# A change to a kernel

A Trainium2 kernel in raw Bass. Each change is traced through the code before it is run; then its result is given, and at the end why.

## The inputs

The reference program's inputs, by name, type and shape:

~~~text
x: float32 [4, 256, 256]
itok_BxS_13_99985: int32 [4, 256]
ctx_2048: float32 [4, 256, 256]
L0_ffn_gate_w: float32 [8, 256]
L0_ffn_w1: float32 [8, 176, 256]
L0_ffn_w2: float32 [8, 256, 176]
L0_ffn_w3: float32 [8, 176, 256]
L0_ffn_sw1: float32 [352, 256]
L0_ffn_sw2: float32 [256, 352]
L0_ffn_sw3: float32 [352, 256]
~~~

## The kernel

This version passes the check below. Parts that the changes do not touch are left out, as marked.

~~~python
from contextlib import ExitStack
import concourse.bass as bass
from concourse import mybir
P = 128
T, D = 1024, 256
KD = D // P
HALVES = 2
TH = T // HALVES
TT = TH // P
EA = 4
FA = 256
IDS_PER_EXPERT = 12500 // EA
EB, IB = 8, 176
SHARED = 2 * IB
SHARED_TILES = -(-SHARED // P)
SHARED_COLS = 2 * KD * P + D
FB = -(-IB // P)
UPC = 2 * IB
EXPERT_COLS = KD * UPC + FB * D
BLOCKS = SHARED_TILES + EB
EPS = 1e-5
E_FLOAT = 2.718281828459045
TOP = 2
# ... lines 24 to 51 stand in the diff
U32 = mybir.dt.uint32
BF16 = mybir.dt.bfloat16
ALU = mybir.AluOpType
ACT = mybir.ActivationFunctionType
AX_X = mybir.AxisListType.X
def build(nc, x, tok, ctx_t, gate_t, w_shared, w_expert, consts, slot_rows, result_rows, out):
    x_tiles = x.rearrange("(t p) d -> p t d", p=P)
    out_tiles = out.rearrange("(t p) d -> p t d", p=P)
    with ExitStack() as ctx:
        def sb(name, shape, dt=F32):
            return ctx.enter_context(nc.sbuf_tensor(name, shape, dt))
        def bank(name):
            return ctx.enter_context(nc.psum_tensor(name, [P, 512], F32))
# ... lines 65 to 71 stand in the diff
        for cols in (P, P, TT * EB, EB * EB, EB * EB, TILES, TOP * HALVES * TT):
            views.append(cst[:, at:at + cols])
            at += cols
# ... lines 75 to 78 left out
        row_no = row_no.rearrange("p (r t) -> p r t", r=TOP)
        before_b = sb("before_b", [P, P], BF16)
        ones_b = sb("ones_b", [P, P], BF16)
        scratch = sb("scratch", [P, TT * TOP * ROW])
        c_raw = scratch[:, 0:EA * KD * D].rearrange("p (e n) -> p e n", e=EA)
# ... lines 84 to 90 stand in the diff
        we_hi = sb("we_hi", [P, EB, EXPERT_COLS], F32R)
        we_lo = sb("we_lo", [P, EB, EXPERT_COLS], F32R)
        g_raw = sb("g_raw", [P, KD, EB])
        g_hl = sb("g_hl", [P, KD, 2 * EB], F32R)
        stat = sb("stat", [P, TT, 6])
        mv = sb("mv", [P, TT, 2])
        var_eps = sb("var_eps", [P, TT])
        rstd = sb("rstd", [P, TT])
# ... lines 99 to 112 stand in the diff
        lexp = sb("lexp", [P, HALVES, TT, EB])
        lsum = sb("lsum", [P, TT])
        lrec = sb("lrec", [P, TT])
        top_w = sb("top_w", [P, TT, 8])
        top_i = sb("top_i", [P, TT, 8], U32)
        top_if = sb("top_if", [P, TT, TOP])
        hit = sb("hit", [P, HALVES, TOP, TT * EB])
        chosen = sb("chosen", [P, HALVES * TT, EB], BF16)
        product = sb("product", [P, TOP, TT * EB])
        picked_e = sb("picked_e", [P, TOP, TT])
        weight = sb("weight", [P, HALVES, TOP, TT])
# ... lines 124 to 130 left out
        all_0 = sb("all_0", [P, 1])
        place = sb("place", [P, TT, EB])
# ... lines 133 to 139 stand in the diff
        slot_in = [tm[:, :, :].rearrange("p a n -> p (a n)")[:, ROW * a:ROW * a + ROW] for a in range(3)]
        slot_in += [sg[:, a, IB:IB + ROW] for a in range(2)]
        act_s = sg[:, :, 0:IB]
        hid_s = hb[:, :, 0:FB * P]
        result_row = sb("result_row", [P, TILES], U32)
        slot_out = hn
        slot_hi, slot_lo, hidt_hi, hidt_lo = (
            [v[:, k, D * a:D * a + D] for a in range(2)] for v in (ht_hi[0], ht_lo[0]) for k in range(KD))
        res = [scratch[:, 0:HALVES * TT * D].rearrange("p (t d) -> p t d", d=D),
               w_raw[:, :, :].rearrange("p a n -> p (a n)")[:, 0:HALVES * TT * D].rearrange("p (t d) -> p t d", d=D)]
# ... lines 150 to 156 stand in the diff
        emptied = sem("emptied")
# ... lines 158 to 164 stand in the diff
        doubled = sem("doubled")
        stats, moments, vars_ready = sem("stats"), sem("moments"), sem("vars_ready")
# ... lines 167 to 173 stand in the diff
        up_a = sem("up_a")
        up_b = sem("up_b")
        masked = sem("masked")
        silus, hiddens = sem("silus"), sem("hiddens")
        hid_his = sem("hid_his")
        hid_los_v, hid_los_p = sem("hid_los_v"), sem("hid_los_p")
        downs = sem("downs")
        gated, counted = sem("gated"), sem("counted")
        link_done = sem("link_done")
        shifted, exps = sem("shifted"), sem("exps")
        chosens, slots_ready, marked = sem("chosens"), sem("slots_ready"), sem("marked")
        experts_ready = sem("experts_ready")
        weight_link, weights_ready = sem("weight_link"), sem("weights_ready")
        shared_added = sem("shared_added")
# ... lines 188 to 193 left out
        combined = sem("combined")
# ... lines 195 to 202 left out
        def block_cols(b):
            return SHARED_COLS if b < SHARED_TILES else EXPERT_COLS
        def block_hi(b):
            return ws_hi[:, b, :] if b < SHARED_TILES else we_hi[:, b - SHARED_TILES, :]
        def block_lo(b):
            return ws_lo[:, b, :] if b < SHARED_TILES else we_lo[:, b - SHARED_TILES, :]
        def block_split(eng, b):
            if b < POOL_BLOCKS:
                eng.wait_ge(w_los_pool, b + 1)
            else:
                eng.wait_ge(w_los_dve, b - POOL_BLOCKS + 1)
        def pair(i):
            return xt[:, 2 * i:2 * i + 2, :].rearrange("p t d -> p (t d)")
        def hidden_split(eng, n):
            if n in VECTOR_LO:
                eng.wait_ge(hid_los_v, VECTOR_LO.index(n) + 1)
            else:
# ... lines 220 to 229 stand in the diff
            for e in range(1, EA):
# ... lines 231 to 249 stand in the diff
                    sp.wait_ge(slot_turned, i - SLOT_INS + 1)
# ... lines 251 to 287 stand in the diff
                if n >= 1:
                    pool.wait_ge(normed, TT * n)
                pool.tensor_tensor(rstd[:, :], var_eps[:, :], power[:, :], ALU.pow).then_inc(rstds, 1)
            def exponent(h, t):
# ... lines 292 to 298 stand in the diff
            def scatter_rows(h):
                if h == 0:
                    pool.wait_ge(emptied, 16 * -(-TILES // EMPTIED))
                pool.wait_ge(slots_ready, h + 1)
                pool.wait_ge(marked, h + 1)
                for c in range(TOP):
# ... lines 305 to 308 left out
                    for t in range(TT):
                        pool.indirect_dma_start(slot_rows, bass.IndirectOffsetOnAxis(slot[:, h, c, t:t + 1], 0),
                                                rows[:, c, t, :], None).then_inc(rows_out, 16)
                        if (h, c, t) == RSQRT_3:
                            rsqrt(3)
            def scatter_results(i):
                pool.wait_ge(slot_done, i + 1)
                pool.indirect_dma_start(result_rows, bass.IndirectOffsetOnAxis(result_row[:, i:i + 1], 0),
                                        slot_out[:, i % SLOT_OUTS, :], None, bounds_check=TOP * T - 1,
                                        oob_is_err=False).then_inc(results_out[i % SLOT_OUTS], 16)
            rsqrt(0)
            for e in range(EA):
# ... lines 321 to 336 stand in the diff
            scatter_rows(0)
            for b in range(POOL_BLOCKS_A, POOL_BLOCKS):
                weights_lo(b)
            scatter_rows(1)
            for i in range(TILES):
# ... lines 342 to 345 left out
        def _(act):
            act.dma_start(xt[:, 2:4, :], x_tiles[:, 2:4, :]).then_inc(x_in[1], 16)
            act.dma_start(cst[:, :], consts).then_inc(cst_in, 16)
            act.dma_start(g_raw[:, :, :], gate_t).then_inc(g_in, 16)
            nc.scalar.preload_act_table(ACT.Silu)
            def ctx_hi(e):
                act.wait_ge(c_in[e], 16)
                act.activation(c_hi[:, e, :], c_raw[:, e, :], ACT.Copy).then_inc(c_his, 1)
            def turn_hi(n, k, src):
# ... lines 355 to 360 stand in the diff
                    act.activation(rows[:, 1, :, 0:D], rows[:, 0, :, 0:D], ACT.Copy).then_inc(doubled, 1)
                    return
                act.wait_ge(rows_out, 16 * TOP * TT)
                for c in range(TOP):
                    act.activation(rows[:, c, :, 0:D], hn[:, :, :], ACT.Copy).then_inc(doubled, 1)
# ... lines 366 to 370 left out
            act.wait_ge(cst_in, 16)
            act.activation(before_b[:, :], before_f, ACT.Copy).then_inc(before_ready, 1)
            for n in range(STEPS):
                if n < B0:
                    act.wait_ge(masked, n + 1)
                    src = tm[:, n % 2, :]
                else:
                    act.wait_ge(up_a, n + 1)
                    src = work[0][:, :]
# ... lines 380 to 402 stand in the diff
                    double(1)
            def split_hi(dst, src, done):
                act.activation(dst, src[:, 0:D], ACT.Copy).then_inc(done, 1)
# ... lines 406 to 410 left out
            def slot_gate(i):
# ... lines 412 to 414 left out
                act.activation(act_s[:, i % 2, :], work[i % 2][:, 0:IB], ACT.Silu).then_inc(slot_silu, 1)
# ... lines 416 to 420 left out
            def slot_store(i):
                act.wait_ge(slot_down, i + 1)
                if i >= SLOT_OUTS:
                    act.wait_ge(results_out[i % SLOT_OUTS], 16 * (i // SLOT_OUTS))
                act.activation(slot_out[:, i % SLOT_OUTS, :], acc[2 + i % 2][:, 0:D], ACT.Copy).then_inc(slot_done, 1)
            slot_copy(0)
            slot_copy(1)
            for i in range(TILES + 2):
                if i < TILES:
                    slot_gate(i)
                if 1 <= i < TILES + 1:
                    hid_copy(i - 1)
                if i + 2 < TILES:
# ... lines 434 to 439 stand in the diff
                h = n % 2
                if n < 2:
                    dve.wait_ge(x_in[2 * h + b], 16)
                else:
                    dve.wait_ge(downs, TILES_A * (h + 1))
                    rows = xt[:, TT * h + 2 * b:TT * h + 2 * b + 2, :].rearrange("p t d -> p (t d)")
                    dve.tensor_tensor(rows, acc[2 * h + b][:, :], rows, ALU.add).then_inc(resid, 1)
                    dve.wait_ge(resid, 2 * h + b + 1)
                for t in range(2 * b, 2 * b + 2):
                    dve.bn_stats(stat[:, t, :], xt[:, TT * h + t, :]).then_inc(stats, 1)
                for t in range(2 * b, 2 * b + 2):
                    dve.wait_ge(stats, TT * n + t + 1)
                    dve.bn_aggr(mv[:, t, :], stat[:, t, :]).then_inc(moments, 1)
                if b == 1:
                    dve.wait_ge(moments, TT * (n + 1))
                    dve.tensor_scalar(var_eps[:, :], mv[:, :, 1], EPS, None, ALU.add).then_inc(vars_ready, 1)
            def norm_apply(n, b):
                h = n % 2
# ... lines 458 to 463 stand in the diff
                    dst = hn[:, t, :] if n != 2 else rows[:, 0, t, 0:D]
                    dve.tensor_scalar(dst, xt[:, TT * h + t, :], mv[:, t, 0:1], rstd[:, t:t + 1],
                                      ALU.subtract, ALU.mult).then_inc(normed, 1)
            def mark_rows(h):
                if h == 0:
                    dve.wait_ge(cst_in, 16)
                else:
                    dve.wait_ge(rows_out, 16 * TOP * TT)
                dve.tensor_copy(rows[:, :, :, D:ROW].bitcast(U32),
                                row_no[:, :, TT * h:TT * h + TT].unsqueeze(3)).then_inc(marked, 1)
            def turn_lo(n, k, src):
                s, h = n // 2, n % 2
                dve.wait_ge(ht_his, KD * n + k + 1)
                dve.tensor_tensor(ht_lo[s][:, k, TH * h:TH * h + TH], src[:, :],
                                  f32(ht_hi[s][:, k, TH * h:TH * h + TH]), ALU.subtract).then_inc(ht_los, 1)
# ... lines 479 to 491 stand in the diff
                links[0] += 1
                ins.then_inc(link_done, 1)
                dve.wait_ge(link_done, links[0])
            def over_experts(ap):
                return ap.unsqueeze(2).broadcast_to([P, TT, EB])
            def choose(h):
# ... lines 498 to 501 left out
                for t in range(TT):
                    ins = dve.max(top_w[:, t, :], logit[:, t, :])
                link(ins)
                for t in range(TT):
                    ins = dve.max_index(top_i[:, t, :], top_w[:, t, :], logit[:, t, :])
                link(ins)
                link(dve.tensor_copy(top_if[:, :, :], top_i[:, :, 0:TOP]))
                for c in range(TOP):
                    ins = dve.tensor_tensor(hit[:, h, c, :].rearrange("p (t e) -> p t e", t=TT), iota,
                                            over_experts(top_if[:, :, c]), ALU.is_equal)
                link(ins)
                dve.tensor_tensor(chosen[:, TT * h:TT * h + TT, :].rearrange("p t e -> p (t e)"),
                                  hit[:, h, 0, :], hit[:, h, 1, :], ALU.add).then_inc(chosens, 1)
                dve.tensor_tensor(lsub[:, h, :, :], logit[:, :, :], over_experts(top_w[:, :, 0]),
                                  ALU.subtract).then_inc(shifted, 1)
            def find_slots(h):
# ... lines 518 to 546 left out
                for c in range(TOP):
                    ins = dve.tensor_tensor(product[:, c, :], hit[:, h, c, :],
# ... lines 549 to 556 left out
            def find_experts():
                f = first[0:1, :, :].rearrange("p h e -> p (h e)").unsqueeze(1).broadcast_to(
                    [1, TILES, HALVES * EB])
                link(dve.tensor_tensor(passed[:, :, :],
                                       tile_no[0:1, :].unsqueeze(2).broadcast_to([1, TILES, HALVES * EB]), f,
                                       ALU.is_ge))
                link(dve.tensor_reduce(passed_n[:, :], passed[:, :, :], AX_X, ALU.add))
# ... lines 564 to 620 stand in the diff
                    dve.wait_ge(g_his, 1)
                    dve.tensor_tensor(g_hl[:, :, EB:2 * EB], g_raw[:, :, :], f32(g_hl[:, :, 0:EB]),
                                      ALU.subtract).then_inc(g_los, 1)
                if n == PICK_A:
                    choose(0)
                if n == SLOTS_A:
                    find_slots(0)
            for b in range(2):
                norm_stats(0, b)
            expert_ids(0, 1)
            expert_ids(0, 2)
            for b in range(2):
                norm_apply(0, b)
# ... lines 634 to 639 stand in the diff
                    h, e = half_a(n), n % TILES_A // (FA // P)
                    dve.wait_ge(up_a, n + 1)
                    if n == 0:
                        dve.wait_ge(ids_step, EA - 1)
                    if n == TILES_A:
                        dve.wait_ge(ids_step, HALVES * (EA - 1))
                    if n >= 2:
                        dve.wait_ge(silus, n - 1)
                        dve.wait_ge(hiddens, n - 1)
                    dve.scalar_tensor_tensor(out=tm[:, n % 2, :], in0=ids[:, TH * h:TH * h + TH],
                                             scalar=float(e), in1=work[n % 2][:, :], op0=ALU.is_equal,
# ... lines 651 to 661 stand in the diff
                            hidden_lo(n - 1)
                        norm_stats(3, 0)
# ... lines 664 to 668 left out
                    dve.wait_ge(silus, n + 1)
                    dve.wait_ge(up_b, n - B0 + 1)
                    hidden_split(dve, n - 2)
                    dve.tensor_tensor(h_in, work[1][:, :], sg[:, n % 2, :], ALU.mult).then_inc(hiddens, 1)
# ... lines 673 to 681 left out
                    hidden_lo(n)
                    if n == B0:
                        for b in range(2):
                            norm_apply(3, b)
                    if n == B0 + 4:
                        weights_lo(BLOCKS - 1)
            def split_lo(dst, src, hi, done):
                dve.tensor_tensor(dst, src[:, 0:D], f32(hi), ALU.subtract).then_inc(done, 1)
            def slot_split(i):
                dve.wait_ge(slot_ins[i % SLOT_INS], 16 * (i // SLOT_INS + 1))
                dve.tensor_copy(result_row[:, i:i + 1],
                                slot_in[i % SLOT_INS][:, D:ROW].bitcast(U32)).then_inc(marks_read, 1)
# ... lines 694 to 697 left out
            def slot_hidden(i):
# ... lines 699 to 701 left out
                dve.tensor_tensor(hid_s[:, i % 2, 0:IB], work[i % 2][:, IB:UPC], act_s[:, i % 2, :],
                                  ALU.mult).then_inc(slot_hid, 1)
# ... lines 704 to 708 left out
            dve.wait_ge(hid_los_v, len(VECTOR_LO))
# ... lines 710 to 713 left out
            for i in range(TILES + 1):
                if i < TILES:
                    slot_hidden(i)
                if i >= 1:
# ... lines 718 to 731 stand in the diff
                if n >= 1:
                    pe.wait_ge(normed, TT * (n + 1))
# ... lines 734 to 736 left out
                for t in range(TT):
# ... lines 738 to 740 left out
                    mm = pe.transpose(dst[:, P * t:P * t + P], src, ident)
                mm.then_inc(turned, 1)
            def up_passes(dst, hi, lo, s, h):
                cols = slice(TH * h, TH * h + TH)
                for k in range(KD):
                    for w, v in ((hi, ht_hi[s]), (hi, ht_lo[s]), (lo, ht_hi[s])):
                        mm = pe.matmul(dst[:, :], w(k), v[:, k, cols], start=(k == 0 and w is hi and v is ht_hi[s]),
                                       stop=(k == KD - 1 and w is lo))
                return mm
            def up(n):
# ... lines 751 to 755 left out
                up_passes(work[n % 2], lambda k: c_hi[:, e, D * k + P * f:D * k + P * f + P],
                          lambda k: c_lo[:, e, D * k + P * f:D * k + P * f + P], 0, h).then_inc(up_a, 1)
            def up_1(n):
# ... lines 759 to 761 left out
                if n == B0:
                    pe.wait_ge(masked, STEPS_A)
                else:
                    pe.wait_ge(silus, n)
# ... lines 766 to 773 left out
            def down(n):
                if n < B0:
                    h, first, last = half_a(n), n % TILES_A == 0, n % TILES_A == TILES_A - 1
                    e, f = n % TILES_A // (FA // P), n % (FA // P)
                    hi, lo = c_hi[:, e, D * f:D * f + D], c_lo[:, e, D * f:D * f + D]
                else:
                    h, g = half_b(n), tile_b(n)
                    first, last = g == 0, g == SHARED_TILES - 1
                    hi, lo = ws_hi[:, g, SHARED_COLS - D:SHARED_COLS], ws_lo[:, g, SHARED_COLS - D:SHARED_COLS]
                    if first:
                        pe.wait_ge(resid, 2 * (h + 1))
                hidden_split(pe, n)
# ... lines 786 to 792 stand in the diff
            def gate(h):
                pe.wait_ge(g_los, 1)
                pe.wait_ge(ht_los, KD * (2 + h + 1))
                for t in range(TT):
                    rows = slice(TH * h + P * t, TH * h + P * t + P)
                    for k in range(KD):
                        for v in (ht_hi[1], ht_lo[1]):
                            mm = pe.matmul(work[3][:, 2 * EB * t:2 * EB * t + 2 * EB], v[:, k, rows], g_hl[:, k, :],
                                           start=(k == 0 and v is ht_hi[1]), stop=(k == KD - 1 and v is ht_lo[1]))
                mm.then_inc(gated, 1)
            def count(h):
# ... lines 804 to 808 left out
                for t in tiles:
                    dst = work[2][:, EB * (t - TT * h):EB * (t - TT * h) + EB]
                    pe.matmul(dst, before_b[:, :], chosen[:, t, :], start=True, stop=(t == 0))
                    for u in range(t):
                        pe.matmul(dst, ones_b[:, :], chosen[:, u, :], start=False, stop=(u == t - 1))
                dst = work[2][:, TT * EB:TT * EB + EB]
# ... lines 815 to 824 stand in the diff
            for n in range(STEPS_A):
                up(n)
                if n == COUNT_A:
                    count(0)
                if n >= LAG_A:
                    down(n - LAG_A)
                for m, at in ((1, LN1B), (2, LN2A)):
                    if n == at["turn"]:
                        for k in range(KD):
# ... lines 834 to 843 stand in the diff
                up_3(n)
                if n > B0:
                    down(n - 1)
                if n == B0 + 2:
                    count(1)
                if n == B0 + 1:
# ... lines 850 to 855 stand in the diff
            pe.wait_ge(hid_zero, 1)
            held = {}
            def slot_turn(i):
                pe.wait_ge(slot_ins[i % SLOT_INS], 16 * (i // SLOT_INS + 1))
                if i >= 2:
                    pe.wait_ge(slot_los, i - 1)
                for k in range(KD):
                    mm = pe.transpose(work[2 + i % 2][:, P * k:P * k + P],
                                      slot_in[i % SLOT_INS][:, P * k:P * k + P], ident)
                mm.then_inc(slot_turned, 1)
            def three(dst, n_slices, v_hi, v_lo, w_of):
                for k in range(n_slices):
                    for i, (v, w) in enumerate(((v_hi, we_hi), (v_hi, we_lo), (v_lo, we_hi))):
                        mm = pe.matmul(dst, v[:, P * k:P * k + P], w_of(w, k), start=(k == 0 and i == 0),
# ... lines 870 to 878 left out
            def hid_turn(i):
                pe.wait_ge(slot_hid, i + 1)
                if i < 2:
                    pe.wait_ge(shared_added, i + 1)
                else:
                    pe.wait_ge(hidt_los, i - 1)
                for k in range(FB):
                    mm = pe.transpose(acc[i % 2][:, P * k:P * k + P], hid_s[:, i % 2, P * k:P * k + P], ident)
                mm.then_inc(hid_turned, 1)
            def slot_results(i):
                pe.wait_ge(hidt_los, i + 1)
                if i < 2:
                    pe.wait_ge(shared_added, 2 + i + 1)
# ... lines 892 to 894 left out
                three(acc[2 + i % 2][:, 0:D], FB, hidt_hi[i % 2], hidt_lo[i % 2],
                      lambda w, k: w[:, bass.ds(e, 1), KD * UPC + D * k:KD * UPC + D * k + D]).then_inc(slot_down, 1)
# ... lines 897 to 907 left out
def kernel(**inputs):
# ... lines 909 to 912 left out
    tok = np.ascontiguousarray(np.asarray(inputs["itok_BxS_13_99985"]).reshape(T))
# ... lines 914 to 925 left out
    down = padded(a["sw2"].T, SHARED_TILES * P).reshape(SHARED_TILES, P, D)
    w_shared = np.ascontiguousarray(np.concatenate([up_1, up_3, down], axis=2))
    up_13 = by_slices(np.concatenate([a["w1"].transpose(0, 2, 1), a["w3"].transpose(0, 2, 1)], axis=2), KD)
    down = by_slices(padded(a["w2"].transpose(0, 2, 1), FB * P), FB)
# ... lines 930 to 935 left out
        np.eye(P, dtype=np.float32),
# ... lines 937 to 949 left out
    args.append(nc.dram_tensor("result_rows", (TOP * T, D), F32, kind="Internal").ap())
# ... lines 951 to 954 left out
~~~

## The check

Each version is built for the chip and then run in the instruction-level simulator with its race detector on. The run must end, and the outputs must be finite and agree with the reference within bounds. A version can fail by a data race, a semaphore race, a deadlock, NaN or inf, wrong values, a read of memory that it has not written, or a refusal by the build. The simulator fills memory that was never written with NaN and refuses most reads of bytes that still belong to an earlier tile.

## Change 1, to the kernel above

~~~diff
--- before.py
+++ after.py
@@ -24,28 +24,32 @@
 TILES_0 = TH * TOP // P + EB - 1
 TILES = T * TOP // P + EB - 1
 ROW = D + 1
-EMPTIED = 3
+EMPTIED = 4
 SLOT_INS, SLOT_OUTS = 5, 4
 NO_ROW = 1 << 20
 TILES_A = EA * FA // P
 STEPS_A = HALVES * TILES_A
 STEPS_B = HALVES * SHARED_TILES
 STEPS = STEPS_A + STEPS_B
-LAG_A = 2
+LAG_A = 3
+SPLITS = LAG_A + 1
 RAW = 2
-READ_0, COMBINE_0 = TILES_0 + SLOT_INS, TILES_0 + SLOT_INS
 B0 = STEPS_A
-LN1B = dict(stats=0, apply=3, turn=5, copy=6)
-LN2A = dict(stats=9, apply=11, turn=12, copy=13)
+LN1B = dict(stats=(-1, -1), apply=(1, 2), turn=4, copy=(5, 5))
+LN2A = dict(stats=(10, 10), apply=(12, 12), turn=13, copy=(13, 13))
 PICK_A, COUNT_A, SLOTS_A = 14, 15, 15
-VECTOR_LO = (1, 3, 5, 7, 8, 10, 11, 12, 13, 14, 15) + tuple(range(STEPS_A, STEPS))
+VECTOR_LO = (0, 1, 3, 5, 7, 8, 10, 11, 12, 13, 14, 15) + tuple(range(STEPS_A, STEPS))
 LO_AT = [1, 3, 5, 6, 8, 10, 12, 14]
 POOL_BLOCKS_A = len(LO_AT)
 POOL_BLOCKS = 10
-HI_AT = [1, 2, 4, 5, 7, 9, 11, 13, 15, 18, 19]
+HI_AT = ((1, 1), (2, 3), (4, 4), (5, 6), (7, 8), (9, 10), (11, 12), (13, 14), (15, 16), (18, 18), (19, 19))
+WARM_SLOTS = 10
 WARM_UPS = 18
+IDS_AT = (5, 6, 7)
+FIRST = 1
 RSQRT_3 = (0, 1, 0)
-WEIGHTS_AT = (8, 10)
+WEIGHTS_AT = 8
+WEIGHT_STEPS = 5
 F32 = mybir.dt.float32
 F32R = mybir.dt.float32r
 I32 = mybir.dt.int32
@@ -65,7 +69,7 @@
         def sem(name):
             return ctx.enter_context(nc.semaphore(name))
         xt = sb("xt", [P, HALVES * TT, D])
-        ids = sb("ids", [P, T])
+        ids = sb("ids", [P, T], BF16)
         cst = sb("cst", [P, 2 * P + TT * EB + 2 * EB * EB + TILES + TOP * HALVES * TT])
         at = 0
         views = []
@@ -84,7 +88,6 @@
         c_hi = sb("c_hi", [P, EA, KD * D], F32R)
         c_lo = sb("c_lo", [P, EA, KD * D], F32R)
         rows = scratch[:, :].rearrange("p (r t n) -> p r t n", r=TOP, t=TT)
-        empty = sb("empty", [P, ROW])
         w_raw = sb("w_raw", [P, RAW, EXPERT_COLS])
         ws_hi = sb("ws_hi", [P, SHARED_TILES, SHARED_COLS], F32R)
         ws_lo = sb("ws_lo", [P, SHARED_TILES, SHARED_COLS], F32R)
@@ -99,14 +102,16 @@
         power = sb("power", [P, TT])
         base_e = sb("base_e", [P, TT, EB])
         hn = sb("hn", [P, TT, D])
+        hn_all = hn[:, :, :].rearrange("p t d -> p (t d)")
+        ids_raw = [w_raw[:, 1, 0:TH].bitcast(I32), hn_all[:, 0:TH].bitcast(I32)]
+        empty = hn_all[:, TH:TH + ROW]
         ht_hi = [sb(f"ht_hi{s}", [P, KD, T], F32R) for s in range(2)]
         ht_lo = [sb(f"ht_lo{s}", [P, KD, T], F32R) for s in range(2)]
         tm = sb("tm", [P, 2, TH])
         sg = sb("sg", [P, 2, TH])
         hb = sb("hb", [P, 2, TH])
-        ids_raw = w_raw[:, 1, 0:T].bitcast(I32)
-        h_hi = [sb(f"h_hi{s}", [P, TH], F32R) for s in range(3)]
-        h_lo = [sb(f"h_lo{s}", [P, TH], F32R) for s in range(3)]
+        h_hi = [sb(f"h_hi{s}", [P, TH], F32R) for s in range(SPLITS)]
+        h_lo = [sb(f"h_lo{s}", [P, TH], F32R) for s in range(SPLITS)]
         logit = sb("logit", [P, TT, EB])
         lmax = sb("lmax", [P, TT])
         lsub = sb("lsub", [P, HALVES, TT, EB])
@@ -133,7 +138,7 @@
         moved = sb("moved", [P, TT, EB])
         slot_f = sb("slot_f", [P, TOP, TT])
         slot = sb("slot", [P, HALVES, TOP, TT], U32)
-        passed = ids[0:1, 0:TILES * HALVES * EB].rearrange("p (i f) -> p i f", i=TILES)
+        passed = tm[0:1, 0, 0:TILES * HALVES * EB].rearrange("p (i f) -> p i f", i=TILES)
         passed_n = sb("passed_n", [1, TILES])
         expert_f = sb("expert_f", [1, TILES])
         expert = sb("expert", [1, TILES], I32)
@@ -150,7 +155,8 @@
         work = [bank(f"work{b}") for b in range(4)]
         acc = [bank(f"acc{b}") for b in range(4)]
         x_in = [sem(f"x_in{i}") for i in range(2 * HALVES)]
-        ids_in, cst_in, g_in = sem("ids_in"), sem("cst_in"), sem("g_in")
+        ids_in = [sem(f"ids_in{h}") for h in range(HALVES)]
+        cst_in, g_in = sem("cst_in"), sem("g_in")
         c_in = [sem(f"c_in{e}") for e in range(EA)]
         w_in = [sem(f"w_in{s}") for s in range(RAW)]
         empty_ready = sem("empty_ready")
@@ -158,7 +164,7 @@
         rows_out = sem("rows_out")
         slot_ins = [sem(f"slot_ins{a}") for a in range(SLOT_INS)]
         results_out = [sem(f"results_out{a}") for a in range(SLOT_OUTS)]
-        res_in = [sem(f"res_in{i}") for i in range(2 * HALVES)]
+        res_in = [sem(f"res_in{i}") for i in range(HALVES * TT)]
         out_done = sem("out_done")
         fills = sem("fills")
         resid = sem("resid")
@@ -167,7 +173,7 @@
         rstds, normed = sem("rstds"), sem("normed")
         turned = sem("turned")
         ht_his, ht_los = sem("ht_his"), sem("ht_los")
-        ids_step, ids_ready = sem("ids_step"), sem("ids_ready")
+        ids_step = sem("ids_step")
         c_his, c_los, w_his = sem("c_his"), sem("c_los"), sem("w_his")
         w_los_pool, w_los_dve = sem("w_los_pool"), sem("w_los_dve")
         g_his, g_los, before_ready = sem("g_his"), sem("g_los"), sem("before_ready")
@@ -220,10 +226,17 @@
                 eng.wait_ge(hid_los_p, n + 1 - sum(v < n for v in VECTOR_LO))
         def f32(ap):
             return ap.bitcast(F32)
+        def results_stand(eng, h):
+            last = (TILES_0 if h == 0 else TILES) - 1
+            for a in range(SLOT_OUTS):
+                i = last - (last - a) % SLOT_OUTS
+                eng.wait_ge(results_out[a], 16 * (i // SLOT_OUTS + 1))
+        def read_results(eng, t, c):
+            eng.dma_start(res[c][:, t, :], result_rows[T * c + P * t:T * c + P * t + P, :]).then_inc(res_in[t], 16)
         @block.sync
         def _(sp):
             sp.dma_start(xt[:, 0:2, :], x_tiles[:, 0:2, :]).then_inc(x_in[0], 16)
-            sp.dma_start(ids_raw, tok.partition_broadcast(P)).then_inc(ids_in, 16)
+            sp.dma_start(ids_raw[0], tok[0:TH].partition_broadcast(P)).then_inc(ids_in[0], 16)
             sp.dma_start(c_raw[:, 0, :], ctx_t[0]).then_inc(c_in[0], 16)
             for i in range(2, 4):
                 sp.dma_start(xt[:, 2 * i:2 * i + 2, :], x_tiles[:, 2 * i:2 * i + 2, :]).then_inc(x_in[i], 16)
@@ -231,19 +244,24 @@
                 sp.dma_start(c_raw[:, e, :], ctx_t[e]).then_inc(c_in[e], 16)
             for b in range(BLOCKS):
                 if b == 1:
-                    sp.wait_ge(ids_step, HALVES * (EA - 1))
+                    sp.wait_ge(ids_step, EA - 1)
                 if b >= RAW:
                     block_split(sp, b - RAW)
                 src = w_shared[b] if b < SHARED_TILES else w_expert[b - SHARED_TILES]
                 sp.dma_start(w_raw[:, b % RAW, 0:block_cols(b)], src).then_inc(w_in[b % RAW], 16)
-                if b == 0:
+                i = EMPTIED * (b - SHARED_TILES)
+                j = min(i + EMPTIED, TILES)
+                if i == 0:
+                    sp.wait_ge(turned, 2 * KD)
+                    sp.dma_start(ids_raw[1], tok[TH:T].partition_broadcast(P)).then_inc(ids_in[1], 16)
                     sp.wait_ge(empty_ready, 2)
-                i, j = EMPTIED * b, min(EMPTIED * b + EMPTIED, TILES)
-                if i < j:
+                if 0 <= i < j:
                     sp.dma_start(slot_rows[P * i:P * j, :].rearrange("(i p) n -> p i n", p=P),
                                  empty[:, :].unsqueeze(1).broadcast_to([P, j - i, ROW])).then_inc(emptied, 16)
             sp.wait_ge(rows_out, 16 * HALVES * TOP * TT)
             def read_slots(i):
+                if i == 0:
+                    sp.wait_ge(experts_ready, 1)
                 if i == 3:
                     sp.wait_ge(hiddens, STEPS)
                 if i >= SLOT_INS:
@@ -251,37 +269,24 @@
                     sp.wait_ge(marks_read, i - SLOT_INS + 1)
                 sp.dma_start(slot_in[i % SLOT_INS], slot_rows[P * i:P * i + P, :]).then_inc(
                     slot_ins[i % SLOT_INS], 16)
-            def read_results(h, b, c):
-                last = (TILES_0 if h == 0 else TILES) - 1
-                for a in range(SLOT_OUTS):
-                    i = last - (last - a) % SLOT_OUTS
-                    sp.wait_ge(results_out[a], 16 * (i // SLOT_OUTS + 1))
-                t = TT * h + 2 * b
-                sp.dma_start(res[c][:, t:t + 2, :], result_rows[T * c + P * t:T * c + P * (t + 2), :].rearrange(
-                    "(t p) d -> p t d", p=P)).then_inc(res_in[2 * h + b], 16)
-            def write(h):
-                for b in range(2):
-                    sp.wait_ge(combined, TOP * (2 * h + b + 1))
-                    t = TT * h + 2 * b
-                    sp.dma_start(out_tiles[:, t:t + 2, :], xt[:, t:t + 2, :]).then_inc(out_done, 16)
             for i in range(TILES):
                 read_slots(i)
-                if READ_0 <= i < READ_0 + 2:
-                    for c in range(TOP):
-                        read_results(0, i - READ_0, c)
-            write(0)
-            for b in range(2):
+            results_stand(sp, 0)
+            for t in range(TT):
                 for c in range(TOP):
-                    read_results(1, b, c)
-            write(1)
-            sp.wait_ge(out_done, 16 * 2 * HALVES)
+                    read_results(sp, t, c)
+            results_stand(sp, 1)
+            for t in range(TT, HALVES * TT, 2):
+                for c in range(TOP):
+                    read_results(sp, t, c)
+            sp.wait_ge(combined, TOP * TT)
+            sp.dma_start(out_tiles[:, 0:TT, :], xt[:, 0:TT, :]).then_inc(out_done, 16)
+            sp.wait_ge(out_done, 16 * (1 + TT))
         @block.gpsimd
         def _(pool):
             pool.memset(ones_b[:, :], 1.0).then_inc(fills, 1)
             pool.memset(power[:, :], -0.5).then_inc(fills, 1)
             pool.memset(base_e[:, :, :], E_FLOAT).then_inc(fills, 1)
-            pool.memset(empty[:, 0:D], 0.0).then_inc(empty_ready, 1)
-            pool.memset(empty[:, D:ROW].bitcast(U32), NO_ROW).then_inc(empty_ready, 1)
             pool.wait_ge(fills, 3)
             def rsqrt(n):
                 pool.wait_ge(vars_ready, n + 1)
@@ -292,7 +297,7 @@
                 pool.wait_ge(shifted, h + 1)
                 pool.tensor_tensor(lexp[:, h, t, :], base_e[:, t, :], lsub[:, h, t, :], ALU.pow).then_inc(exps, 1)
             def weights_lo(b):
-                pool.wait_ge(w_his, b + 1)
+                pool.wait_ge(w_his, 2 * (b + 1))
                 cols = block_cols(b)
                 pool.tensor_tensor(block_lo(b), w_raw[:, b % RAW, 0:cols], f32(block_hi(b)),
                                    ALU.subtract).then_inc(w_los_pool, 1)
@@ -321,16 +326,19 @@
                 pool.wait_ge(c_his, e + 1)
                 pool.tensor_tensor(c_lo[:, e, :], c_raw[:, e, :], f32(c_hi[:, e, :]),
                                    ALU.subtract).then_inc(c_los, 1)
+            rsqrt(1)
             for n in range(STEPS_A):
                 if n not in VECTOR_LO:
                     pool.wait_ge(hid_his, n + 1)
-                    if n >= 3:
-                        pool.wait_ge(downs, n - 2)
-                    pool.tensor_tensor(h_lo[n % 3][:, :], hb[:, n % 2, :], f32(h_hi[n % 3][:, :]),
+                    if n >= SPLITS:
+                        pool.wait_ge(downs, n - SPLITS + 1)
+                    pool.tensor_tensor(h_lo[n % SPLITS][:, :], hb[:, n % 2, :], f32(h_hi[n % SPLITS][:, :]),
                                        ALU.subtract).then_inc(hid_los_p, 1)
-                if n == LN1B["stats"]:
-                    rsqrt(1)
-                if n == LN2A["stats"]:
+                if n == LN1B["turn"]:
+                    pool.wait_ge(turned, 2 * KD)
+                    pool.memset(empty[:, 0:D], 0.0).then_inc(empty_ready, 1)
+                    pool.memset(empty[:, D:ROW].bitcast(U32), NO_ROW).then_inc(empty_ready, 1)
+                if n == LN2A["stats"][1]:
                     rsqrt(2)
                 if n in LO_AT:
                     weights_lo(LO_AT.index(n))
@@ -355,6 +363,11 @@
                 s, h = n // 2, n % 2
                 act.wait_ge(turned, KD * n + k + 1)
                 act.activation(ht_hi[s][:, k, TH * h:TH * h + TH], src[:, :], ACT.Copy).then_inc(ht_his, 1)
+            def weights_hi(b, part):
+                if part == 0:
+                    act.wait_ge(w_in[b % RAW], 16 * (b // RAW + 1))
+                cols = slice(part * block_cols(b) // 2, (part + 1) * block_cols(b) // 2)
+                act.activation(block_hi(b)[:, cols], w_raw[:, b % RAW, cols], ACT.Copy).then_inc(w_his, 1)
             def double(h):
                 act.wait_ge(normed, TT * (3 + h))
                 if h == 0:
@@ -380,23 +393,21 @@
                 if n >= 2:
                     act.wait_ge(hiddens, n - 1)
                 act.activation(sg[:, n % 2, :], src, ACT.Silu).then_inc(silus, 1)
-                if n == LN1B["copy"]:
+                for m, at in ((1, LN1B), (2, LN2A)):
                     for k in range(KD):
-                        turn_hi(1, k, work[2 + k])
-                if n == LN2A["copy"]:
-                    for k in range(KD):
-                        turn_hi(2, k, work[2 + k])
+                        if n == at["copy"][k]:
+                            turn_hi(m, k, work[2 + k])
                 if n == B0 + 1:
                     for k in range(KD):
                         turn_hi(3, k, work[2 + k])
                 act.wait_ge(hiddens, n + 1)
-                if n >= 3:
-                    act.wait_ge(downs, n - 2)
-                act.activation(h_hi[n % 3][:, :], hb[:, n % 2, :], ACT.Copy).then_inc(hid_his, 1)
-                if n in HI_AT:
-                    b = HI_AT.index(n)
-                    act.wait_ge(w_in[b % RAW], 16 * (b // RAW + 1))
-                    act.activation(block_hi(b), w_raw[:, b % RAW, 0:block_cols(b)], ACT.Copy).then_inc(w_his, 1)
+                if n >= SPLITS:
+                    act.wait_ge(downs, n - SPLITS + 1)
+                act.activation(h_hi[n % SPLITS][:, :], hb[:, n % 2, :], ACT.Copy).then_inc(hid_his, 1)
+                for b, steps in enumerate(HI_AT):
+                    for part, step in enumerate(steps):
+                        if n == step:
+                            weights_hi(b, part)
                 if n == LN2A["turn"] + 1:
                     double(0)
                 if n == B0 + 2:
@@ -434,6 +445,13 @@
                     slot_copy(i + 2)
                 if i >= 2:
                     slot_store(i - 2)
+            results_stand(act, 1)
+            for t in range(TT + 1, HALVES * TT, 2):
+                for c in range(TOP):
+                    read_results(act, t, c)
+            for t in range(TT, HALVES * TT):
+                act.wait_ge(combined, 2 * TOP * (t // 2) + TOP + t % 2 + 1)
+                act.dma_start(out_tiles[:, t, :], xt[:, t, :]).then_inc(out_done, 16)
         @block.vector
         def _(dve):
             def norm_stats(n, b):
@@ -458,6 +476,9 @@
                 dve.wait_ge(rstds, n + 1)
                 if n == 1:
                     dve.wait_ge(turned, KD)
+                if n == 3 and b == 0:
+                    dve.wait_ge(emptied, 16 * -(-TILES // EMPTIED))
+                    dve.wait_ge(ids_step, HALVES * (EA - 1))
                 if n == 2:
                     dve.wait_ge(c_los, EA)
                 for t in range(2 * b, 2 * b + 2):
@@ -479,13 +500,12 @@
             def expert_ids(h, e):
                 cols = slice(TH * h, TH * h + TH)
                 if e == 1:
-                    if h == 0:
-                        dve.wait_ge(ids_in, 16)
-                    dve.tensor_scalar(ids[:, cols], ids_raw[:, cols], float(IDS_PER_EXPERT), None,
+                    dve.wait_ge(ids_in[h], 16)
+                    dve.tensor_scalar(ids[:, cols], ids_raw[h][:, :], float(IDS_PER_EXPERT), None,
                                       ALU.is_ge).then_inc(ids_step, 1)
                     return
                 dve.wait_ge(ids_step, (EA - 1) * h + e - 1)
-                dve.scalar_tensor_tensor(out=ids[:, cols], in0=ids_raw[:, cols], scalar=float(e * IDS_PER_EXPERT),
+                dve.scalar_tensor_tensor(out=ids[:, cols], in0=ids_raw[h][:, :], scalar=float(e * IDS_PER_EXPERT),
                                          in1=ids[:, cols], op0=ALU.is_ge, op1=ALU.add).then_inc(ids_step, 1)
             links = [0]
             def link(ins):
@@ -564,57 +584,65 @@
                 link(dve.scalar_tensor_tensor(out=expert_f[:, :], in0=passed[:, :, EB], scalar=-float(EB),
                                               in1=passed_n[:, :], op0=ALU.mult, op1=ALU.add))
                 dve.tensor_scalar(expert[:, :], expert_f[:, :], -1.0, None, ALU.add).then_inc(experts_ready, 1)
-            def find_weights(h):
-                dve.wait_ge(exps, TT * (h + 1))
-                link(dve.tensor_reduce(lsum[:, :], lexp[:, h, :, :], AX_X, ALU.add))
-                link(dve.reciprocal(lrec[:, :], lsum[:, :]))
-                for c in range(TOP):
-                    ins = dve.tensor_tensor(product[:, c, :], hit[:, h, c, :],
-                                            lexp[:, h, :, :].rearrange("p t e -> p (t e)"), ALU.mult)
-                link(ins)
-                link(dve.tensor_reduce(picked_e[:, :, :],
-                                       product[:, :, :].rearrange("p c (t e) -> p c t e", t=TT), AX_X, ALU.add))
-                link(dve.tensor_tensor(weight[:, h, :, :], picked_e[:, :, :],
-                                       lrec[:, :].unsqueeze(1).broadcast_to([P, TOP, TT]), ALU.mult))
+            def find_weights(h, step):
+                if step == 0:
+                    dve.wait_ge(exps, TT * (h + 1))
+                    dve.tensor_reduce(lsum[:, :], lexp[:, h, :, :], AX_X, ALU.add).then_inc(weight_link, 1)
+                elif step == 1:
+                    for c in range(TOP):
+                        ins = dve.tensor_tensor(product[:, c, :], hit[:, h, c, :],
+                                                lexp[:, h, :, :].rearrange("p t e -> p (t e)"), ALU.mult)
+                    ins.then_inc(weight_link, 1)
+                elif step == 2:
+                    dve.wait_ge(weight_link, WEIGHT_STEPS * h + 1)
+                    dve.reciprocal(lrec[:, :], lsum[:, :]).then_inc(weight_link, 1)
+                elif step == 3:
+                    dve.wait_ge(weight_link, WEIGHT_STEPS * h + 2)
+                    dve.tensor_reduce(picked_e[:, :, :], product[:, :, :].rearrange("p c (t e) -> p c t e", t=TT),
+                                      AX_X, ALU.add).then_inc(weight_link, 1)
+                else:
+                    dve.wait_ge(weight_link, WEIGHT_STEPS * h + 4)
+                    dve.tensor_tensor(weight[:, h, :, :], picked_e[:, :, :],
+                                      lrec[:, :].unsqueeze(1).broadcast_to([P, TOP, TT]),
+                                      ALU.mult).then_inc(weight_link, 1)
             def add_shared(h):
                 dve.wait_ge(downs, B0 + SHARED_TILES * (h + 1))
                 for b in range(2 * h, 2 * h + 2):
                     dve.tensor_tensor(pair(b), acc[b][:, :], pair(b), ALU.add).then_inc(shared_added, 1)
             def weights_lo(b):
-                dve.wait_ge(w_his, b + 1)
+                dve.wait_ge(w_his, 2 * (b + 1))
                 dve.tensor_tensor(block_lo(b), w_raw[:, b % RAW, 0:block_cols(b)], f32(block_hi(b)),
                                   ALU.subtract).then_inc(w_los_dve, 1)
             def hidden_lo(n):
                 dve.wait_ge(hid_his, n + 1)
-                if n >= 3:
-                    dve.wait_ge(downs, n - 2)
-                dve.tensor_tensor(h_lo[n % 3][:, :], hb[:, n % 2, :], f32(h_hi[n % 3][:, :]),
+                if n >= SPLITS:
+                    dve.wait_ge(downs, n - SPLITS + 1)
+                dve.tensor_tensor(h_lo[n % SPLITS][:, :], hb[:, n % 2, :], f32(h_hi[n % SPLITS][:, :]),
                                   ALU.subtract).then_inc(hid_los_v, 1)
-            def combine(h, b):
-                dve.wait_ge(res_in[2 * h + b], 16 * TOP)
+            def combine(b):
                 for c in range(TOP):
-                    if c == 1:
-                        dve.wait_ge(combined, TOP * (2 * h + b) + 1)
-                    for t in range(2 * b, 2 * b + 2):
-                        rows_t = xt[:, TT * h + t, :]
-                        ins = dve.scalar_tensor_tensor(out=rows_t, in0=res[c][:, TT * h + t, :],
-                                                       scalar=weight[:, h, c, t:t + 1], in1=rows_t,
-                                                       op0=ALU.mult, op1=ALU.add)
-                    ins.then_inc(combined, 1)
+                    for t in (2 * b, 2 * b + 1):
+                        if c == 0:
+                            dve.wait_ge(res_in[t], 16 * TOP)
+                        else:
+                            dve.wait_ge(combined, 2 * TOP * b + 1 + t % 2)
+                        dve.scalar_tensor_tensor(out=xt[:, t, :], in0=res[c][:, t, :],
+                                                 scalar=weight[:, t // TT, c, t % TT:t % TT + 1], in1=xt[:, t, :],
+                                                 op0=ALU.mult, op1=ALU.add).then_inc(combined, 1)
             def between(n):
                 for m, at in ((1, LN1B), (2, LN2A)):
                     for b in range(2):
-                        if n == at["stats"] + b:
+                        if n == at["stats"][b]:
                             norm_stats(m, b)
-                        if n == at["apply"] + (b if m != 2 else 0):
+                        if n == at["apply"][b]:
                             norm_apply(m, b)
                             if m == 2 and b == 1:
                                 mark_rows(0)
-                    if n == at["copy"]:
-                        for k in range(KD):
+                    for k in range(KD):
+                        if n == at["copy"][k]:
                             turn_lo(m, k, work[2 + k])
-                if n < EA - 1:
-                    expert_ids(1, n + 1)
+                if n in IDS_AT:
+                    expert_ids(1, IDS_AT.index(n) + 1)
                 if n == 2:
                     dve.wait_ge(g_in, 16)
                     dve.tensor_copy(g_hl[:, :, 0:EB], g_raw[:, :, :]).then_inc(g_his, 1)
@@ -634,6 +662,8 @@
             expert_ids(0, 3)
             for k in range(KD):
                 turn_lo(0, k, work[2 + k])
+            for b in range(2):
+                norm_stats(1, b)
             for n in range(STEPS):
                 h_in = hb[:, n % 2, :]
                 if n < B0:
@@ -651,11 +681,14 @@
                                              op1=ALU.mult).then_inc(masked, 1)
                     if n - 1 in VECTOR_LO:
                         hidden_lo(n - 1)
-                    between(n)
+                    if n >= FIRST:
+                        between(n)
                     dve.wait_ge(silus, n + 1)
                     if n >= 2:
                         hidden_split(dve, n - 2)
                     dve.tensor_tensor(h_in, sg[:, n % 2, :], tm[:, n % 2, :], ALU.mult).then_inc(hiddens, 1)
+                    if n < FIRST:
+                        between(n)
                 else:
                     if n == B0:
                         if n - 1 in VECTOR_LO:
@@ -718,14 +751,13 @@
                     hid_split(i - 1)
                 if i + 2 < TILES:
                     slot_split(i + 2)
-                if i in WEIGHTS_AT:
-                    find_weights(WEIGHTS_AT.index(i))
-                if i == COMBINE_0:
-                    dve.wait_ge(shared_added, 2 * HALVES)
-                    for b in range(2):
-                        combine(0, b)
-            for b in range(2):
-                combine(1, b)
+                if WEIGHTS_AT <= i < WEIGHTS_AT + HALVES * WEIGHT_STEPS:
+                    h, step = divmod(i - WEIGHTS_AT, WEIGHT_STEPS)
+                    find_weights(h, step)
+            dve.wait_ge(shared_added, 2 * HALVES)
+            dve.wait_ge(weight_link, HALVES * WEIGHT_STEPS)
+            for b in range(2 * HALVES):
+                combine(b)
         @block.tensor
         def _(pe):
             def turn(n, k, dst):
@@ -786,7 +818,7 @@
                 for t in range(TT):
                     rows, cols = slice(P * t, P * t + P), slice(D * (t % 2), D * (t % 2) + D)
                     for i, (v, w) in enumerate(((h_hi, hi), (h_hi, lo), (h_lo, hi))):
-                        mm = pe.matmul(acc[2 * h + t // 2][:, cols], v[n % 3][:, rows], w,
+                        mm = pe.matmul(acc[2 * h + t // 2][:, cols], v[n % SPLITS][:, rows], w,
                                        start=(first and i == 0 and t % 2 == 0), stop=(last and i == 2),
                                        skip_group_check=True)
                 mm.then_inc(downs, 1)
@@ -815,10 +847,12 @@
                 for u in range(tiles[-1] + 1):
                     mm = pe.matmul(dst, ones_b[:, :], chosen[:, u, :], start=(u == 0), stop=(u == tiles[-1]))
                 mm.then_inc(counted, 1)
+            def warm_up():
+                pe.matmul(work[0][:, :], ones_b[:, :], ones_b[:, :].unsqueeze(1).broadcast_to([P, TH // P, P]),
+                          start=True, stop=True)
             pe.wait_ge(fills, 1)
             for _ in range(WARM_UPS):
-                pe.matmul(work[0][:, :], ones_b[:, :], ones_b[:, :].unsqueeze(1).broadcast_to([P, TH // P, P]),
-                          start=True, stop=True)
+                warm_up()
             pe.wait_ge(cst_in, 16)
             for k in range(KD):
                 turn(0, k, work[2 + k])
@@ -834,10 +868,11 @@
                             turn(m, k, work[2 + k])
                 if n == PICK_A:
                     gate(0)
-            down(STEPS_A - 2)
+            down(STEPS_A - 3)
             for n in range(B0, STEPS):
                 up_1(n)
                 if n == B0:
+                    down(STEPS_A - 2)
                     down(STEPS_A - 1)
                 if n == B0 + 2:
                     gate(1)
@@ -850,6 +885,9 @@
                     for k in range(KD):
                         turn(3, k, work[2 + k])
             down(STEPS - 1)
+            pe.wait_ge(silus, STEPS)
+            for _ in range(WARM_SLOTS):
+                warm_up()
             pe.wait_ge(experts_ready, 1)
             pe.wait_ge(w_los_dve, BLOCKS - POOL_BLOCKS)
             pe.wait_ge(w_los_pool, POOL_BLOCKS)
~~~

### Trace

1. The diff, in its order.
   - Constants: EMPTIED 4, LAG_A 3, SPLITS 4; new step numbers; 0 joins VECTOR_LO; HI_AT becomes pairs.
   - `ids` becomes BF16. `empty` and the second `ids_raw` become views of `hn`; the first `ids_raw` stays in `w_raw[:,1]`.
   - `h_hi`/`h_lo` go from 3 to 4 buffers each. `passed` moves from `ids` to `tm`.
   - Semaphores: `ids_in` per half, `res_in` per tile, `ids_ready` gone.
   - SP: halved token loads, emptying from block 3, an `experts_ready` wait, new result reads and output write.
   - Pool: `rsqrt(1)` earlier, `empty` memsets at step 4, `w_his` doubled.
   - ACT: weight copies in two parts, half of the second-half result reads, four output writes.
   - DVE: emptied/ids waits in `norm_apply(3)`, weights in five steps, combine at the end, `between` after the product at step 0.
   - PE: four split slots, three trailing downs, 10 warm-ups.

2. Values. TILES_A = 8, STEPS_A = B0 = 16, STEPS = 22, SHARED_TILES = 3, BLOCKS = 11, TILES_0 = 15, TILES = 23, EXPERT_COLS = 1216.

3. Space grows: h buffers +4096, `ids` −2048, `empty` −1028, so +1020 bytes per partition. Does it fit? In bytes: xt 8192, ids 2048, cst 1820, before_b and ones_b 512, scratch 8224, c 16384, w_raw 9728, ws 18432, we 77824, gate and norm smalls 688 at most, hn 4096, ht 32768, tm/sg/hb 12288, h 16384: about 209.3 thousand. The printed routing tiles (logit to result_row) add about 2700, giving about 212 000. The Trainium skill puts the usable part at about 208 KiB = 212 992. About 1 KB remains for seven left-out lines (124 to 130) and any padding. The two printed routing tiles on each side of these lines are 4 to 128 bytes each, and `first` as HALVES × EB is 64. This stays open, since the lines are not printed; nothing printed exceeds the limit.

4. `ids` as BF16 holds counts 0 to 3, which are exact. In-place `in1=ids[:, cols]` runs on DVE with `ids_step` waits: (0,2) waits 1, (0,3) waits 2, (1,2) waits 4, (1,3) waits 5. The mask at n=0 waits 3 and at n=8 waits 6. SP overwrites `w_raw[:,1]` at b=1 after `ids_step` 3, when the last half-0 read has finished. Closed.

5. `hn` reuse. Can the ids DMA (columns 0–511) land while PE still reads the normed rows? SP at b=3 waits `turned` 2*KD = 4; turn(0) gives 2 and turn(1) gives 4, and PE matmuls complete in order per the PSUM page. Pool memsets columns 512–768 after the same count, and SP waits `empty_ready` 2 before reading them. The next writer is `norm_apply(3,0)`, which waits `emptied` 16*6 = 96 and `ids_step` 6. Emptying runs at b=3..8 with i = 0,4,..,20: six DMAs, the last of 3 tiles, covering all 23. At b=0..2 i is negative and at b=9,10 i ≥ j, so no DMA goes out. Closed.

6. Does that chain deadlock? DVE at step 5 waits `ids_in[1]`. SP reaches b=3 after `w_los_pool` 2, which Pool gives at n=3; it needs `w_his` 4, from ACT step 3. `turned` 4 comes from PE at n=4, which needs `normed` 8, from DVE steps 1 and 2. Those need `rstds` 2, from Pool `rsqrt(1)` after the c_lo loop. None needs DVE past step 4. The `emptied` wait needs SP b=8, so block 6, which Pool splits at n=12, before B0. No cycle.

7. Early `norm_stats(1)` overwrites `mv` and `var_eps`. Pool's read of `var_eps` for n=0 preceded `rstds` 1, which DVE waited for. `turn_lo(0)` waits `ht_his`, which follows the transposes of the normed rows, so the `mv` reads have ended. `rsqrt(1)` waits `normed` 4 before changing `rstd`. Closed.

8. Lag 3 with four slots. Step n writes slot n%4 after `downs` n-3, so down(n-4) is complete. PE's loop ends with down(12); then 13, and inside B0 14 and 15, each once. Pool's counts: n=2 gives 3-2=1, 4 gives 2, 6 gives 3, 9 gives 4, in step with its four splits. `norm_stats(2)` at step 10 waits `downs` 8, given by down(7) at PE n=10, which needs `hidden_lo(7)` from DVE step 8. At B0, `hidden_lo(15)` is first on DVE, and down(14), down(15) follow `up_1(16)`, so the `downs` 16 wait of `norm_stats(3,0)` is met.

9. LN2A: apply at 12 waits `rstds` 3, from Pool n=10; the turn at PE n=13 needs `normed` 12 and down(10), whose split is at DVE step 11. ACT and DVE then copy at 13. `gate(0)` at PE n=14 waits `ht_los` 6, which step 13 gave. No cycle.

10. Weight halves: 768 splits at 384 and 1216 at 608. Part 1 has no `w_in` wait, but ACT is in order and part 0 waited. Parts finish in block order, so `w_his` 2(b+1) means both parts are done; 22 matches 11 blocks. SP reloads only after the low split.

11. `passed` uses 368 columns of `tm[0:1,0]`, overlapping slot_in[0] and [1]. Can a slot load overwrite it? `read_slots(0)` waits `experts_ready`, raised after the linked reads; later slots follow on SP. `tm` serves masks only for n < B0. The call of `find_experts` is in left-out lines; that it precedes DVE's first `slot_split` is not visible.

12. Weight steps. i = 8..17 gives h=0 then h=1. The counts are 5h+1 lsum, +2 product, +3 lrec, +4 picked, +5 weight. lrec waits 1, picked waits 2, weight waits 4. For h=1, `lsum` and `product` are rewritten after the wait on 4, and lrec after the wait on 6, which also covers the old weight. Combine waits 10. Closed.

13. Results. `results_stand(eng,0)` covers tiles 11..14, and `(eng,1)` 19..22. Can a later scatter fill an earlier count? `slot_store` i waits the slot's previous increment before reuse, so only one is in flight per semaphore. Each `res_in[t]` gets two DMAs and combine waits the full 32. `res[0]` overwrites rows after `rows_out` 256; `res[1]` in `w_raw` follows slot results, which follow PE's waits on all low splits.

14. `combined`: b adds 4b+1..4b+4, with c=1 waiting 4b+1 or 4b+2. SP writes tiles 0–3 at 8; ACT waits 4(t//2)+3 for even t and +4 for odd t. `out_done` = 16*5 = 80 = all five writes. ACT issues its odd reads before it waits, so no cycle forms.

15. Final warm-ups write `work[0]` after `silus` 22, when ACT's last read of that bank is done; B's product reads `work[1]`. No two engines meet there.

16. Every followed change closes. The riskiest new access is the ids and empty data inside `hn`, closed by `sp.wait_ge(turned, 2 * KD)` and `dve.wait_ge(emptied, 16 * -(-TILES // EMPTIED))`. What remains is the tight SBUF total and the unseen placement of `find_experts`. The forecast is that it passes.

Verdict before the run: it passes the check (chance of passing: 77 in 100).

### Result

The version passed the check.

## Why change 1 passed

A near version was refused by the build:

~~~text
ValueError: I-199: Engine Pool is invalid for TensorScalarPtr instruction. Must be DVE. A scalar_tensor_tensor runs only on the Vector engine (DVE), and the compiler refuses the program. Use nc.vector.scalar_tensor_tensor
  line 980, in kernel: build(nc, *args)
  line 289, in build: @block.gpsimd
  line 337, in _: expert_ids(pool, 1, e)
  line 241, in expert_ids: eng.scalar_tensor_tensor(out=ids[:, cols], in0=ids_raw[:, cols], scalar=float(e * IDS_PER_EXPERT),
~~~

From that version to this one (the hunks that bear on the fault; 15 others are left out):

~~~diff
--- before.py
+++ after.py
@@ -46,4 +46,5 @@
 WARM_SLOTS = 10
 WARM_UPS = 18
+IDS_AT = (5, 6, 7)
 FIRST = 1
 RSQRT_3 = (0, 1, 0)
@@ -231,18 +234,8 @@
         def read_results(eng, t, c):
             eng.dma_start(res[c][:, t, :], result_rows[T * c + P * t:T * c + P * t + P, :]).then_inc(res_in[t], 16)
-        def expert_ids(eng, h, e):
-            cols = slice(TH * h, TH * h + TH)
-            if e == 1:
-                eng.wait_ge(ids_in, 16)
-                eng.tensor_scalar(ids[:, cols], ids_raw[:, cols], float(IDS_PER_EXPERT), None,
-                                  ALU.is_ge).then_inc(ids_step[h], 1)
-                return
-            eng.wait_ge(ids_step[h], e - 1)
-            eng.scalar_tensor_tensor(out=ids[:, cols], in0=ids_raw[:, cols], scalar=float(e * IDS_PER_EXPERT),
-                                     in1=ids[:, cols], op0=ALU.is_ge, op1=ALU.add).then_inc(ids_step[h], 1)
         @block.sync
         def _(sp):
             sp.dma_start(xt[:, 0:2, :], x_tiles[:, 0:2, :]).then_inc(x_in[0], 16)
-            sp.dma_start(ids_raw, tok.partition_broadcast(P)).then_inc(ids_in, 16)
+            sp.dma_start(ids_raw[0], tok[0:TH].partition_broadcast(P)).then_inc(ids_in[0], 16)
             sp.dma_start(c_raw[:, 0, :], ctx_t[0]).then_inc(c_in[0], 16)
             for i in range(2, 4):
@@ -334,6 +328,4 @@
                                    ALU.subtract).then_inc(c_los, 1)
             rsqrt(1)
-            for e in range(1, EA):
-                expert_ids(pool, 1, e)
             for n in range(STEPS_A):
                 if n not in VECTOR_LO:
@@ -499,4 +498,14 @@
                 dve.tensor_tensor(ht_lo[s][:, k, TH * h:TH * h + TH], src[:, :],
                                   f32(ht_hi[s][:, k, TH * h:TH * h + TH]), ALU.subtract).then_inc(ht_los, 1)
+            def expert_ids(h, e):
+                cols = slice(TH * h, TH * h + TH)
+                if e == 1:
+                    dve.wait_ge(ids_in[h], 16)
+                    dve.tensor_scalar(ids[:, cols], ids_raw[h][:, :], float(IDS_PER_EXPERT), None,
+                                      ALU.is_ge).then_inc(ids_step, 1)
+                    return
+                dve.wait_ge(ids_step, (EA - 1) * h + e - 1)
+                dve.scalar_tensor_tensor(out=ids[:, cols], in0=ids_raw[h][:, :], scalar=float(e * IDS_PER_EXPERT),
+                                         in1=ids[:, cols], op0=ALU.is_ge, op1=ALU.add).then_inc(ids_step, 1)
             links = [0]
             def link(ins):
@@ -633,4 +642,6 @@
                         if n == at["copy"][k]:
                             turn_lo(m, k, work[2 + k])
+                if n in IDS_AT:
+                    expert_ids(1, IDS_AT.index(n) + 1)
                 if n == 2:
                     dve.wait_ge(g_in, 16)
~~~

The place most easily broken is the second token half. Its ids are now computed in the step loop from a buffer inside `hn`. Two things must hold.

First, the engine. `expert_ids` is now defined inside the vector block and calls `dve.scalar_tensor_tensor`, reached through `if n in IDS_AT:` at steps 5, 6 and 7. The near version took the engine as an argument and ran `expert_ids(pool, 1, e)`. Its e = 1 call is a `tensor_scalar`; e = 2 is the first to reach `eng.scalar_tensor_tensor`. The message refuses exactly that: "Engine Pool is invalid for TensorScalarPtr instruction. Must be DVE." The rule comes from the message, and the build stops there, so nothing later in the near version was run.

Second, the memory. The ids DMA and the `empty` memsets overwrite `hn` only after `turned` reaches 2*KD = 4, when both earlier transposes of `hn` are done. The next writer, `norm_apply(3, 0)`, waits for `emptied` 16*6 = 96 and `ids_step` 6. The near version loaded all the tokens into one `ids_raw`; where that buffer and `empty` lay in it is not printed. No run shows what dropping those waits would do.

On a chip. No chip run of this version is shown, and a pass in the simulator leaves that open.

The trace in hindsight. The forecast was right. Steps 4 to 6 decide it: step 4 places the in-place operation on DVE, where the near version issued it on Pool and was refused, though the step names no engine rule; step 5 closes the `hn` reuse; step 6 closes the wait chain. The sums recount: 209 196 bytes for the large tiles and gate smalls, 2692 for the routing tiles, 211 888 in all before the left-out lines. The pass settles the space doubt of step 3 and the `find_experts` placement of step 11 for the simulator. Step 7 leans on the unprinted wait of `turn(0)`, and step 11 on an unprinted call.

To carry over. When work is moved between Pool and DVE, check each instruction kind against the engine that issues it: by the message, `scalar_tensor_tensor` builds only on DVE. When its input moves into a shared buffer, check the waits before the fill and before the next writer.
